# A change to a kernel

A Trainium2 kernel in raw Bass. Each change is traced through the code before it is run; then its result is given, and at the end why.

## The inputs

From the reference program:

~~~python
kernel_name = 'mk_gnn_resnorm_d4_gnn_r8_b9b66f'
~~~

The reference program's inputs, by name, type and shape:

~~~text
x: float32 [6250, 64]
src: int32 [200000]
dst: int32 [200000]
edge_attr_16: float32 [200000, 16]
edge_attr_64: float32 [200000, 64]
L0_gnn_We1: float32 [64, 64]
L0_gnn_be1: float32 [64]
L0_gnn_Wm1: float32 [64, 64]
L0_gnn_bm1: float32 [64]
L0_gnn_eps1: float32 [1]
L0_gnn_gamma1: float32 [64]
L0_gnn_beta1: float32 [64]
L0_gnn_We2: float32 [64, 64]
L0_gnn_be2: float32 [64]
L0_gnn_Wm2: float32 [64, 64]
L0_gnn_bm2: float32 [64]
L0_gnn_eps2: float32 [1]
L0_gnn_gamma2: float32 [64]
L0_gnn_beta2: float32 [64]
L1_gnn_w_i: float32 [64]
L1_gnn_w_j: float32 [64]
L3_gnn_W_e: float32 [16, 64]
L3_gnn_b_e: float32 [64]
L3_gnn_W_gin: float32 [64, 64]
L3_gnn_b_gin: float32 [64]
L3_gnn_gamma: float32 [64]
L3_gnn_beta: float32 [64]
~~~

## The kernel

This version passes the check below. Parts that the changes do not touch are left out, as marked.

~~~python
import concourse.bass as bass
from concourse import mybir
from contextlib import ExitStack
f32 = mybir.dt.float32
bf16 = mybir.dt.bfloat16
i32 = mybir.dt.int32
ALU = mybir.AluOpType
ACT = mybir.ActivationFunctionType
AX = mybir.AxisListType.X
P = 128
W = 80
N = 6250
E = 200000
D = 64
D3 = 16
NT = -(-N // P)
NP = NT * P
LAST = N - (NT - 1) * P
C = 8
GE = C * P
RING = 4
G = -(-E // GE)
G += -G % RING
ROUNDS = G // RING
EP = G * GE
Q = G // 2
PASSES_MAX = -(-(N + 1) // W)
EPS = 1e-5
SLOPE = 0.01
# ... lines 30 to 36 stand in the diff
    if isinstance(value, int) and value <= 0:
        return
    eng.wait_ge(sem, value)
def over_groups(eng, step, tail=None, begin=None, peel_last=False):
    begin = begin or (lambda i: None)
    begin(0)
    for r in range(RING):
        step(0, r)
    with eng.Fori(1, ROUNDS - peel_last) as i:
        begin(i)
        for r in range(RING):
            step(i, r)
    if peel_last:
        begin(ROUNDS - 1)
        for r in range(RING):
            step(ROUNDS - 1, r)
    begin(ROUNDS)
    if tail is not None:
        tail()
class Chain:
    def __init__(self, eng, sem):
        self.eng, self.sem, self.count = eng, sem, 0
    def then(self, instruction):
        instruction.then_inc(self.sem, 1)
        self.count += 1
        self.eng.wait_ge(self.sem, self.count)
def build_program(nc, x, src, src_looked_up, dst, edge16, edge64, We2, be2, Wm2, bm2, eps2, gamma2, beta2,
                  w_i, w_j, W_e, b_e, W_gin, b_gin, gamma3, beta3, out):
    with ExitStack() as ctx:
        def sb(name, shape, dt=f32, where=ctx):
            return where.enter_context(nc.sbuf_tensor(name, shape, dt))
        def sem(name, where=ctx):
            return where.enter_context(nc.semaphore(name))
        bank = [ctx.enter_context(nc.psum_tensor(f"bank{j}", [P, BANK], f32)) for j in range(6)]
        wide = ctx.enter_context(nc.psum_tensor("wide", [P, 2 * BANK], f32))
# ... lines 72 to 74 left out
        ones = sb("ones", [P, P])
        iota0 = sb("iota0", [P, P])
        iota = sb("iota", [P, W])
# ... lines 78 to 85 stand in the diff
        passes = sb("passes", [1, 1], i32)
        node_sum = sb("node_sum", [D + 1, NP + W])
        xn = sb("xn", [P, NT, D])
        out_deg = sb("out_deg", [P, NT])
        rows = sb("rows", [P, 2, NT, D])
# ... lines 91 to 101 left out
        def set_starts(start):
            for k, lag in enumerate(LAGS):
                nc.vector.tensor_copy(start_i[0:1, k, lag:lag + G], start[0:1, :])
        def start_layer():
# ... lines 106 to 111 stand in the diff
            lo_i = sb("lo_i", [Q, 2 * GE], i32, ps)
            byrow = [sb(f"byrow{j}", [Q, 2 * GE], f32, ps) for j in range(3)]
            iota_i = sb("iota_i", [P, P + 1], i32, ps)
# ... lines 115 to 126 left out
            with nc.Block() as block:
                @block.sync
                def _(sp):
                    sp.dma_start(dst_i[:, :], dst.rearrange("(q e) -> q e", q=Q)).then_inc(s_idx, 16)
                    sp.dma_start(src_i[:, :], src.rearrange("(q e) -> q e", q=Q)).then_inc(s_idx, 16)
                    sp.dma_start(xn[:, :, :], x.rearrange("(t p) d -> p t d", p=P)).then_inc(s_w, 16)
# ... lines 133 to 143 left out
                    for h in range(2):
                        at = slice(h * D, (h + 1) * D)
                        sp.dma_start(WeBD[at, at], We2).then_inc(s_w, 16)
                        sp.dma_start(WmBD[at, at], Wm2).then_inc(s_w, 16)
# ... lines 148 to 160 left out
                def _(dve):
# ... lines 162 to 191 left out
                    nc.vector.tensor_reduce(least[:, :], wsq[:, :], AX, ALU.add).then_inc(s_norm, 1)
# ... lines 193 to 242 left out
        S = {n: sem(n) for n in (
            "attr_in", "idx_in", "gathered",
            "x_turned", "a_turned", "a_kept", "e_product", "e_done", "summed", "m_done", "m_product", "msg_done",
            "hot_done", "scattered", "added",
            "hist_done", "moved", "may_gather",
            "v_a", "v_b", "scaled", "keys_done", "masked", "keys_turned", "hot_turned", "hot_kept", "max_found",
# ... lines 249 to 252 left out
        ring_sems = {n: [sem(f"{n}{r}") for r in range(RING)] for n in ("attr_in", "idx_in", "gathered")}
        def gathered_by(layer, i, r):
            chunks = gathered_chunks(layer, r)
            return 16 * (C - chunks) + 16 * chunks * (i + 1)
        def next_pass(layer):
# ... lines 258 to 264 left out
            with nc.Block() as block:
                @block.sync
                def _(sp):
                    for s in S.values():
                        sp.sem_clear(s)
                    for name in ("attr_in", "idx_in"):
                        for s in ring_sems[name]:
                            sp.sem_clear(s)
                @block.gpsimd
                def _(pool):
                    for r, s in enumerate(ring_sems["gathered"]):
                        pool.wait_ge(s, gathered_by(layer, ROUNDS - 1, r))
                    pool.dma_reset()
                    for s in ring_sems["gathered"]:
                        pool.sem_clear(s)
        def edge_loads(layer, idx, attr, attr_dram):
            idx_view = src.rearrange("(i r p c) -> i r p c", r=RING, p=P, c=C)
            attr_view = None if attr is None else attr_dram.rearrange("(i r p c) d -> i r p (c d)", r=RING, p=P, c=C)
            def program(sp, attr_used, after_round=lambda i: None, peel_last=False):
                def step(i, r):
                    if not (isinstance(i, int) and i == 0):
                        sp.wait_ge(ring_sems["gathered"][r], gathered_by(layer, i - 1, r))
                    sp.dma_start(idx[:, r, :], idx_view[i, r]).then_inc(ring_sems["idx_in"][r], 16)
                    if attr is not None:
                        need(sp, attr_used, RING * i + r - (RING - 1))
                        sp.dma_start(attr[:, r, :], attr_view[i, r]).then_inc(ring_sems["attr_in"][r], 16)
                    if r == RING - 1:
                        after_round(i)
                over_groups(sp, step, peel_last=peel_last)
            return program
        def gathers(layer, xg, idx):
            def program(pool, rows_used):
                def step(i, r):
                    pool.wait_ge(ring_sems["idx_in"][r], 16 * (i + 1))
                    need(pool, rows_used, RING * i + r - (RING - 1))
                    pool.sem_inc(S["may_gather"], 1)
                    for c in range(C if isinstance(i, int) and i == 0 else gathered_chunks(layer, r)):
                        nc.gpsimd.indirect_dma_start(xg[:, r, c, 0:D + (layer == 1)], None, table[layer][:, :],
                                                     bass.IndirectOffsetOnAxis(ap=idx[:, r, c:c + 1], axis=0),
                                                     ).then_inc(ring_sems["gathered"][r], 16)
                over_groups(pool, step)
            return program
        def one_hot(hot, i, r, ring=2):
            n = RING * i + r
            col = dst_rel[:, bass.ds(n * C, C)] if not isinstance(n, int) else dst_rel[:, n * C:(n + 1) * C]
            return nc.vector.tensor_tensor(hot[:, r % ring], iota[:, :].unsqueeze(1).to_broadcast([P, C, W]),
                                           col.unsqueeze(2).to_broadcast([P, C, W]), ALU.is_equal)
        class Windows:
            def __init__(self, lag):
                self.lag, self.count = lag, RING if lag == 1 else RING + 1
            def load(self, i):
                at = RING * i
                cols = slice(at, at + self.count) if isinstance(at, int) else bass.ds(at, self.count)
                self.held = nc.values_load_multi_w_load_instructions(
                    start_i[0:1, LAGS.index(self.lag), cols], engines=(mybir.EngineType.DVE,), min_val=0, max_val=NP)[1]
            def of(self, r, lag):
                return bass.ds(self.held[r - lag + self.lag], W)
        PIECE = -(-NT // RING)
        PIECES = [(r * PIECE, min((r + 1) * PIECE, NT)) for r in range(RING)]
# ... lines 324 to 333 stand in the diff
                self.tile_b = sb(f"tile_b{layer}", [P, RE], f32, where)
                self.tile_key = sb(f"tile_key{layer}", [P, RE], bf16, where)
                self.match = sb(f"match{layer}", [P, 2, PIECE, RE], bf16, where)
            def load(self, sp, i):
# ... lines 338 to 346 stand in the diff
                    dve.wait_ge(S["split"], 2 * k + 1)
                    if k < 2:
                        nc.vector.tensor_tensor(rest, from_, split[:, :, k, :], ALU.subtract).then_inc(S["split"], 1)
                        dve.wait_ge(S["split"], 2 * k + 2)
            def keys(self, dve, i):
                k = 3 * (i - 1)
                lo_b, hi_b, tile_b, tile_key = self.lo_b, self.hi_b, self.tile_b, self.tile_key
                dve.wait_ge(S["src_in"], 16 * i)
                nc.vector.tensor_scalar(lo_b[:, :], self.src_b[:, :], P - 1, None, ALU.bitwise_and)
                nc.vector.tensor_scalar(hi_b[:, :], self.src_b[:, :], 7, None, ALU.arith_shift_right).then_inc(S["keys_step"], 1)
                dve.wait_ge(S["keys_step"], k + 1)
                nc.vector.tensor_scalar(tile_b[:, :], hi_b[:, :], 1.0, None, ALU.add).then_inc(S["keys_step"], 1)
                dve.wait_ge(S["keys_step"], k + 2)
                nc.vector.scalar_tensor_tensor(out=tile_key[:, :], in0=lo_b[:, :], scalar=part[:, 0:1], in1=tile_b[:, :],
                                               op0=ALU.is_equal, op1=ALU.mult).then_inc(S["keys_step"], 1)
                dve.wait_ge(S["keys_step"], k + 3)
                dve.sem_inc(S["keys_made"], 1)
            def search(self, dve, i, r):
                q = RING * (i - 1) + r
                need(dve, S["looked"], q - 1)
                for t in range(*PIECES[r]):
                    last = nc.vector.tensor_scalar(self.match[:, r % 2, t - PIECES[r][0], :], self.tile_key[:, :], float(t + 1), None, ALU.is_equal)
                last.then_inc(S["matched"], 1)
            def look(self, pe, i, r):
                q = RING * (i - 1) + r
                pe.wait_ge(S["matched"], q + 1)
                if r == 0:
                    need(pe, S["chosen"], i - 1)
                for t in range(*PIECES[r]):
                    for c in range(self.count):
                        last = nc.tensor.matmul(self.at[c], self.match[:, r % 2, t - PIECES[r][0], c * P:(c + 1) * P],
                                                self.split[:, t].rearrange("p k d -> p (k d)"), start=(t == 0 and c % 2 == 0), stop=(t == NT - 1),
                                                skip_group_check=True)
                last.then_inc(S["looked"], 1)
            def choose(self, dve, i, xg):
                dve.wait_ge(S["looked"], RING * i)
                need(dve, S[self.reader], RING * i)
# ... lines 384 to 391 stand in the diff
        with ExitStack() as ls:
            xg = sb("xg", [P, RING, C, D], f32, ls)
            idx = sb("idx", [P, RING, C], i32, ls)
# ... lines 395 to 399 left out
            msg = sb("msg", [P, 2, C, D], f32, ls)
            hot = sb("hot", [P, 2, C, W], f32, ls)
            lo_hot = sb("lo_hot", [P, 2, C, P], bf16, ls)
            hi_hot = sb("hi_hot", [P, 2, C, NT], bf16, ls)
            pA, pE, pM, pG = bank[0], bank[1], bank[2], bank[3]
            pX = [bank[4], bank[5]]
            pH = wide
            lookup = Lookup(0, ls, "x_turned", [wide[:, BANK:2 * BANK]])
            with nc.Fori(0, npasses):
                with nc.Block() as block:
                    load = edge_loads(0, idx, attr, edge64)
                    gather = gathers(0, xg, idx)
                    @block.sync
                    def _(sp):
                        lookup.load(sp, 1)
                        load(sp, S["a_turned"], lambda i: lookup.load(sp, i + 2) if ahead(i) else None, peel_last=True)
# ... lines 416 to 419 left out
                    def _(pe):
# ... lines 421 to 435 left out
                        def step(i, r):
                            n, b = RING * i + r, r % 2
                            first = isinstance(n, int) and n == 0
                            pe.wait_ge(ring_sems["attr_in"][r], 16 * (i + 1))
# ... lines 440 to 443 left out
                            pe.wait_ge(ring_sems["gathered"][r], gathered_by(0, i, r))
                            need(pe, S["chosen"], i)
                            need(pe, S["m_done"], n - 1)
                            for j in range(4):
                                last = nc.tensor.transpose(pX[b][:, j * P:(j + 1) * P],
                                                           xg[:, r, 2 * j:2 * j + 2, :].rearrange("p c d -> p (c d)"), ident[:, :])
# ... lines 450 to 462 left out
                            if ahead(i):
                                lookup.look(pe, i + 1, r)
                        def tail():
                            message(G - 1, 1)
                            scatter(G - 1, 1)
                        pe.wait_ge(S["split"], 5)
                        over_groups(pe, step, tail, peel_last=True)
                    @block.scalar
                    def _(act):
                        def messages(n, b):
                            act.wait_ge(S["m_product"], n + 1)
                            need(act, S["scattered"], n - 1)
                            nc.scalar.activation(msg[:, b].rearrange("p c d -> p (c d)"), pM[:, :], ACT.Silu).then_inc(S["msg_done"], 1)
                        def step(i, r):
# ... lines 477 to 480 left out
                            if not (isinstance(n, int) and n == 0):
# ... lines 482 to 484 left out
                            nc.scalar.activation(eaT[:, :], pE[:, :], ACT.Silu, bias=be_col[:, 0:1]).then_inc(S["e_done"], 1)
                        over_groups(act, step, lambda: messages(G - 1, 1))
                    @block.vector
# ... lines 488 to 494 stand in the diff
                        def add(n, r):
                            at = windows.of(r, 1)
                            dve.wait_ge(S["scattered"], n + 1)
                            need(dve, S["added"], n)
                            nc.vector.tensor_tensor(node_sum[0:D, at], node_sum[0:D, at], pG[0:D, 0:W], ALU.add).then_inc(S["added"], 1)
                        def step(i, r):
                            n, b = RING * i + r, r % 2
                            cols = bass.ds(n * C, C) if not isinstance(n, int) else slice(n * C, (n + 1) * C)
                            if ahead(i):
                                lookup.search(dve, i + 1, r)
                            if r == 0 and not (isinstance(i, int) and i == 0):
                                lookup.choose(dve, i, xg)
                            need(dve, S["scattered"], n - 1)
                            one_hot(hot, i, r).then_inc(S["hot_done"], 1)
                            need(dve, S["hist_done"], n - 1)
                            nc.vector.tensor_tensor(lo_hot[:, b], iota0[:, :].unsqueeze(1).to_broadcast([P, C, P]),
                                                    src_lo[:, cols].unsqueeze(2).to_broadcast([P, C, P]), ALU.is_equal)
                            nc.vector.tensor_tensor(hi_hot[:, b], iota0[:, 0:NT].unsqueeze(1).to_broadcast([P, C, NT]),
                                                    src_hi[:, cols].unsqueeze(2).to_broadcast([P, C, NT]), ALU.is_equal).then_inc(S["keys_done"], 1)
                            if ahead(i) and r == RING - 1:
                                lookup.keys(dve, i + 2)
                            if r == 0:
                                windows.load(i)
                            if not (isinstance(n, int) and n == 0):
# ... lines 519 to 522 left out
                            nc.vector.tensor_tensor(sumT[:, :], pX[b][:, :], eaT[:, :], ALU.add).then_inc(S["summed"], 1)
                            dve.wait_ge(S["summed"], n + 1)
                            need(dve, S["m_product"], n - 1)
# ... lines 526 to 531 stand in the diff
                for t in range(t0, min(t0 + per, NT)):
                    last = nc.tensor.transpose(bank[j % 2][:, (t - t0) * features:(t - t0 + 1) * features],
                                               node_sum[0:features, t * P:(t + 1) * P], ident[0:features, 0:features])
                last.then_inc(s_turn, 1)
        def read_tiles(dve, features, per, s_turn, s_used, use):
            for j, t0 in enumerate(range(0, NT, per)):
                dve.wait_ge(s_turn, j + 1)
                k = min(per, NT - t0)
                view = bank[j % 2][:, 0:k * features].rearrange("p (t f) -> p t f", f=features)
# ... lines 541 to 546 left out
        class LayerNorm:
            def __init__(self, y, where):
                self.y = y
                self.centred, self.squared, self.var, self.root, self.own = (sem("ln_" + n, where) for n in (
                    "centred", "squared", "var", "root", "own"))
            def vector(self, dve, done):
                chain = Chain(dve, self.own)
                for a, z in HALVES:
                    y, mean = self.y[:, a:z, :], stat[:, 0, a:z]
                    chain.then(nc.vector.tensor_reduce(mean, y, AX, ALU.add))
                    chain.then(nc.vector.tensor_scalar(mean, mean, 1.0 / D, None, ALU.mult))
                    nc.vector.tensor_tensor(y, y, mean.unsqueeze(2).to_broadcast([P, z - a, D]), ALU.subtract).then_inc(self.centred, 1)
                for h, (a, z) in enumerate(HALVES):
                    var = stat[:, 1, a:z]
                    dve.wait_ge(self.squared, h + 1)
                    chain.then(nc.vector.tensor_reduce(var, rows[:, 1, a:z, :], AX, ALU.add))
                    nc.vector.tensor_scalar(var, var, 1.0 / D, EPS, ALU.mult, ALU.add).then_inc(self.var, 1)
                for h, (a, z) in enumerate(HALVES):
# ... lines 565 to 567 left out
                    done(h, a, z, nc.vector.tensor_tensor(xn[:, a:z, :], self.y[:, a:z, :],
                                                          var.unsqueeze(2).to_broadcast([P, z - a, D]), ALU.mult))
            def scalar(self, act):
                for h, (a, z) in enumerate(HALVES):
                    act.wait_ge(self.centred, h + 1)
                    nc.scalar.square(rows[:, 1, a:z, :], self.y[:, a:z, :]).then_inc(self.squared, 1)
# ... lines 574 to 581 left out
        def clear_sums(pool, s_turn, banks):
            pool.wait_ge(s_turn, banks)
            nc.gpsimd.memset(node_sum[:, :], 0.0)
        with ExitStack() as ls:
            s_v, s_turn, s_used, s_o, s_part, s_total, s_var, s_std, s_xn, s_copied, s_key, s_ready, s_store = (
                sem("n0_" + n, ls) for n in ("v", "turn", "used", "o", "part", "total", "var", "std", "xn", "copied", "key",
                                             "ready", "store"))
# ... lines 589 to 594 stand in the diff
                tot = sb("tot", [P, 8], f32, ns)
                eps1 = sb("eps1", [P, 1], f32, ns)
                scale = sb("scale", [P, D], f32, ns)
                shift = sb("shift", [P, D], f32, ns)
                y = rows[:, 0]
                norm0 = LayerNorm(y, ns)
                with nc.Block() as block:
                    @block.tensor
                    def _(pe):
                        transposes(pe, D, 8, s_turn, s_used)
                        pe.wait_ge(s_part, 2)
                        nc.tensor.matmul(bank[2][:, 0:2], ones[:, :], parts[:, :], start=True, stop=True).then_inc(s_total, 1)
# ... lines 607 to 612 left out
                    def _(act):
                        act.wait_ge(s_o, 1)
                        nc.scalar.activation(rows[:, 1].rearrange("p t d -> p (t d)"), y.rearrange("p t d -> p (t d)"), ACT.Square,
                                             accum_out=parts[:, 1:2]).then_inc(s_part, 1)
# ... lines 617 to 619 left out
                        for h, (a, z) in enumerate(HALVES):
                            act.wait_ge(s_xn, h + 1)
                            nc.scalar.copy(keyed[:, a:z, 0:D], xn[:, a:z, :]).then_inc(s_copied, 1)
                    @block.sync
                    def _(sp):
                        sp.wait_ge(s_copied, 2)
                        store_halves(sp, table[1], keyed, s_ready, s_store)
                    @block.vector
                    def _(dve):
# ... lines 629 to 631 left out
                        read_tiles(dve, D, 8, s_turn, s_used, lambda a, z, v: nc.vector.scalar_tensor_tensor(
                            out=y[:, a:z, :], in0=xn[:, a:z, :], scalar=eps1[:, 0:1], in1=v, op0=ALU.mult, op1=ALU.add))
# ... lines 634 to 636 left out
                        nc.vector.tensor_reduce(parts[:, 0:1], y.rearrange("p t d -> p (t d)"), AX, ALU.add).then_inc(s_part, 1)
                        start_layer()
                        dve.wait_ge(s_total, 1)
                        chain.then(nc.vector.tensor_scalar(tot[:, 0:2], bank[2][:, 0:2], 1.0 / (N * D), None, ALU.mult))
# ... lines 641 to 650 left out
                        chain.then(nc.vector.tensor_tensor(y, y, xn[:, :, :], ALU.add))
                        chain.then(nc.vector.scalar_tensor_tensor(out=y, in0=y, scalar=0.0, in1=xn[:, :, :], op0=ALU.max, op1=ALU.add))
                        norm0.vector(dve, lambda h, a, z, last: last.then_inc(s_xn, 1))
                        for h, (a, z) in enumerate(HALVES):
                            dve.wait_ge(s_xn, h + 1)
                            chain.then(nc.vector.tensor_tensor(y[:, a:z, :], xn[:, a:z, :],
# ... lines 657 to 666 stand in the diff
            tops = sb("tops", [W, 2], f32, ls)
            top = sb("top", [W, 1], f32, ls)
            topD = sb("topD", [W, W], f32, ls)
# ... lines 670 to 673 left out
            picked = sb("picked", [W, 2, W], f32, ls)
            cols2 = sb("cols2", [W, 2], f32, ls)
            ea = sb("ea", [P, C], f32, ls)
# ... lines 677 to 683 stand in the diff
            with nc.Fori(0, npasses):
                with nc.Block() as block:
                    load = edge_loads(1, idx, None, None)
                    gather = gathers(1, xg, idx)
                    @block.sync
                    def _(sp):
                        def windows_si(i):
                            if not (isinstance(i, int) and i == 0):
                                return
                            sp.wait_ge(S["si_kept"], 1)
# ... lines 694 to 700 stand in the diff
                    def reached(n, lag):
                        return not (isinstance(n, int) and n < lag)
                    @block.tensor
                    def _(pe):
# ... lines 705 to 717 left out
                        def scatter(n, r):
                            pe.wait_ge(S["msg_done"], n + 1)
                            need(pe, S["added"], n)
                            for c in range(C):
                                last = nc.tensor.matmul(pG[0:D + 1, 0:W], msg[:, r % 2, c, :], hot[:, r, c, :], start=(c == 0), stop=(c == C - 1))
# ... lines 723 to 727 left out
                        def step(i, r):
# ... lines 729 to 733 left out
                            for c in range(C):
                                last = nc.tensor.transpose(pO[0:W, c * P:(c + 1) * P], hot[:, r, c, :], ident[:, :])
                            last.then_inc(S["hot_turned"], 1)
                            if reached(n, 2):
                                look_up(n - 2, r % 2)
                            if reached(n, 1):
# ... lines 740 to 745 stand in the diff
                            spread_max(G - 1)
                            scatter(G - 2, (G - 2) % RING)
                            look_up(G - 1, 1)
# ... lines 749 to 755 stand in the diff
                            act.wait_ge(S["factor_in"], n + 1)
                            need(act, S["scaled"], n)
                            nc.scalar.activation(fac[:, :], drop[:, :], ACT.Exp).then_inc(S["factor_done"], 1)
                            act.wait_ge(S["exp_in"], n + 1)
                            need(act, S["msg_done"], n)
# ... lines 761 to 767 stand in the diff
                            n = RING * i + r
                            keep_rows(i, r)
                            if reached(n, 2):
                                exps(n - 2)
                            act.wait_ge(S["hot_done"], n + 1)
                            act.wait_ge(S["rows_kept"], n + 1)
                            need(act, S["keys_turned"], n)
                            for c in range(C):
                                last = nc.scalar.activation(mask[:, c, :], hot[:, r, c, :], ACT.Copy, scale=kept[:, r, c, D:D + 1])
# ... lines 777 to 782 left out
                        def tail():
                            exps(G - 2)
                            exps(G - 1)
                        over_groups(act, step, tail)
                    @block.vector
                    def _(dve):
                        windows = Windows(3)
                        def scores(n, at):
                            k = 6 * n
                            dve.wait_ge(S["max_spread"], n + 1)
                            if isinstance(n, int) and n == 0:
                                dve.wait_ge(S["si_in"], 16)
                            nc.vector.tensor_tensor(sc[:, 0, :], max_row[:, at], si_all[:, at], ALU.add).then_inc(S["v_a"], 1)
                            nc.vector.tensor_tensor(picked[:, 0, :], si_all[0:W, at], ident[0:W, 0:W], ALU.mult)
                            dve.wait_ge(S["v_a"], k + 1)
                            nc.vector.tensor_tensor(max_row[:, at], max_row[:, at], pR[:, 0:W], ALU.max).then_inc(S["v_b"], 1)
                            dve.wait_ge(S["v_b"], n + 1)
                            nc.vector.tensor_tensor(sc[:, 1, :], max_row[:, at], si_all[:, at], ALU.add).then_inc(S["v_a"], 1)
# ... lines 801 to 810 left out
                            nc.vector.tensor_reduce(cols2[:, :], picked[:, :, :], AX, ALU.add).then_inc(S["cols_done"], 1)
# ... lines 812 to 822 left out
                        def messages(n, r, at):
                            dve.wait_ge(S["factor_done"], n + 1)
                            need(dve, S["added"], n)
                            nc.vector.tensor_tensor(node_sum[:, at], node_sum[:, at], fac[:, :],
# ... lines 827 to 829 left out
                            nc.vector.tensor_copy(msg[:, r % 2, :, D], ex[:, :])
                            nc.vector.tensor_tensor(msg[:, r % 2, :, 0:D], kept[:, r, :, 0:D], ex[:, :].unsqueeze(2).to_broadcast([P, C, D]),
                                                    ALU.mult).then_inc(S["msg_done"], 1)
                        def maxima(n):
                            dve.wait_ge(S["keys_turned"], n + 1)
                            for h in range(2):
                                last = nc.vector.tensor_reduce(tops[:, h:h + 1], pK[h][0:W, :], AX, ALU.max)
# ... lines 837 to 842 left out
                        def add(n, at):
                            dve.wait_ge(S["scattered"], n + 1)
                            dve.wait_ge(S["scaled"], n + 1)
                            nc.vector.tensor_tensor(node_sum[:, at], node_sum[:, at],
# ... lines 847 to 854 stand in the diff
                                maxima(n - 1)
                            if reached(n, 3):
                                add(n - 3, windows.of(r, 3))
# ... lines 858 to 863 stand in the diff
                            maxima(G - 1)
                            exponents(G - 2, (G - 2) % RING)
                            messages(G - 2, (G - 2) % RING, windows.of(0, 2))
                            add(G - 2, windows.of(1, 3))
                            scores(G - 1, windows.of(1, 2))
                            exponents(G - 1, (G - 1) % RING)
                            messages(G - 1, (G - 1) % RING, windows.of(1, 2))
                            add(G - 1, windows.of(2, 3))
                        nc.vector.tensor_tensor(rows[:, 0], xn[:, :, :], over_tiles(vec["w_i"][:, :]), ALU.mult).then_inc(S["si_prod"], 1)
                        dve.wait_ge(S["si_prod"], 1)
                        nc.vector.tensor_reduce(stat[:, 2, :], rows[:, 0], AX, ALU.add).then_inc(S["si_prod"], 1)
                        dve.wait_ge(S["si_prod"], 2)
# ... lines 876 to 882 stand in the diff
                "n1_v", "n1_turn", "n1_used", "n1_deg", "n1_root", "n1_xn", "n1_table", "n1_store"))
            y = rows[:, 0]
            norm1 = LayerNorm(y, ls)
            xg2 = sb("xg2", [P, RING, C, D + 1])
            with nc.Block() as block:
# ... lines 888 to 900 left out
                def _(sp):
                    store_halves(sp, table[2], rows[:, 1], s_table, s_store)
                @block.vector
                def _(dve):
                    chain = Chain(dve, s_v)
                    def use(a, z, v):
# ... lines 907 to 909 left out
                        return nc.vector.scalar_tensor_tensor(out=y[:, a:z, :], in0=y[:, a:z, :], scalar=0.0, in1=xn[:, a:z, :],
# ... lines 911 to 918 left out
                    for h, (a, z) in enumerate(HALVES):
                        dve.wait_ge(s_xn, h + 1)
                        nc.vector.tensor_tensor(rows[:, 1, a:z, :], xn[:, a:z, :], stat[:, 4, a:z].unsqueeze(2).to_broadcast([P, z - a, D]),
                                                ALU.mult).then_inc(s_table, 1)
        with ExitStack() as ls:
            xg = xg2
            idx = sb("idx2", [P, RING, C], i32, ls)
            hot = sb("hot2", [P, 2, C, W], f32, ls)
            pG2 = [bank[0], bank[1]]
            lookup = Lookup(2, ls, "scattered", [wide[:, 0:BANK], wide[:, BANK:2 * BANK], bank[5]])
            with nc.Fori(0, npasses):
                with nc.Block() as block:
                    load = edge_loads(2, idx, None, None)
                    gather = gathers(2, xg, idx)
                    @block.sync
                    def _(sp):
                        lookup.load(sp, 1)
                        load(sp, None, lambda i: lookup.load(sp, i + 2) if ahead(i) else None, peel_last=True)
# ... lines 937 to 940 left out
                    def _(pe):
                        def step(i, r):
                            n, b = RING * i + r, r % 2
                            pe.wait_ge(ring_sems["gathered"][r], gathered_by(2, i, r))
                            need(pe, S["chosen"], i)
                            pe.wait_ge(S["hot_done"], n + 1)
                            need(pe, S["added"], n - 1)
                            for c in range(C):
                                last = nc.tensor.matmul(pG2[b][0:D + 1, 0:W], xg[:, r, c, :], hot[:, b, c, :], start=(c == 0), stop=(c == C - 1))
                            last.then_inc(S["scattered"], 1)
                            if ahead(i):
                                lookup.look(pe, i + 1, r)
                        pe.wait_ge(S["split"], 5)
                        over_groups(pe, step, peel_last=True)
                    @block.vector
# ... lines 956 to 962 stand in the diff
                        def add(n, r):
                            at = windows.of(r, 1)
                            dve.wait_ge(S["scattered"], n + 1)
                            need(dve, S["added"], n)
                            nc.vector.tensor_tensor(node_sum[:, at], node_sum[:, at], pG2[(r - 1) % 2][0:D + 1, 0:W],
                                                    ALU.add).then_inc(S["added"], 1)
                        def step(i, r):
                            n, b = RING * i + r, r % 2
                            first = isinstance(i, int) and i == 0
                            if ahead(i):
                                lookup.search(dve, i + 1, r)
                            if r == 0 and not first:
                                lookup.choose(dve, i, xg)
                            need(dve, S["scattered"], n - 1)
                            one_hot(hot, i, r).then_inc(S["hot_done"], 1)
                            if ahead(i) and r == RING - 1:
                                lookup.keys(dve, i + 2)
                            if r == 0:
                                windows.load(i)
                            if not (isinstance(n, int) and n == 0):
                                add(n - 1, r)
                        over_groups(dve, step, lambda: add(G - 1, 0), last_window, peel_last=True)
                next_pass(2)
        with ExitStack() as ls:
# ... lines 987 to 989 left out
            y = rows[:, 0]
            norm2 = LayerNorm(y, ls)
            in_deg = stat[:, 3, :]
            with nc.Block() as block:
                @block.tensor
                def _(pe):
                    transposes(pe, D + 1, 7, s_turn, s_used)
                    for j, t0 in enumerate(range(0, NT, 4)):
# ... lines 998 to 1000 left out
                        for t in tiles:
                            last = nc.tensor.transpose(bank[2 + j % 2][0:D, (t - t0) * P:(t - t0 + 1) * P], xn[:, t, :], ident[:, :])
# ... lines 1003 to 1007 left out
                def _(act):
# ... lines 1009 to 1011 left out
                    for j, t0 in enumerate(range(0, NT, 4)):
                        act.wait_ge(s_xturn, j + 1)
                        cols = slice(t0 * P, min(t0 + 4, NT) * P)
                        nc.scalar.copy(node_sum[0:D, cols], bank[2 + j % 2][0:D, 0:cols.stop - cols.start]).then_inc(s_xkept, 1)
# ... lines 1016 to 1037 left out
        with ExitStack() as ls:
            xg = sb("xg3", [P, RING, C, D], f32, ls)
# ... lines 1040 to 1042 left out
            msg = sb("msg3", [P, 2, C, D], f32, ls)
            hot = sb("hot3", [P, 2, C, W], f32, ls)
            pA, pG = bank[0], bank[1]
            pE = [bank[2], bank[3]]
            lookup = Lookup(3, ls, "summed", [wide[:, 0:BANK], wide[:, BANK:2 * BANK]])
            with nc.Fori(0, npasses):
                with nc.Block() as block:
                    load = edge_loads(3, idx, attr, edge16)
                    gather = gathers(3, xg, idx)
                    @block.sync
                    def _(sp):
                        lookup.load(sp, 1)
                        load(sp, S["a_turned"], lambda i: lookup.load(sp, i + 2) if ahead(i) else None, peel_last=True)
# ... lines 1056 to 1059 left out
                    def _(pe):
                        def scatter(n, b):
# ... lines 1062 to 1064 left out
                            for c in range(C):
                                last = nc.tensor.matmul(pG[0:D, 0:W], msg[:, b, c, :], hot[:, b, c, :], start=(c == 0), stop=(c == C - 1))
                            last.then_inc(S["scattered"], 1)
                        def step(i, r):
                            n, b = RING * i + r, r % 2
                            pe.wait_ge(ring_sems["attr_in"][r], 16 * (i + 1))
                            need(pe, S["a_kept"], n)
                            nc.tensor.transpose(pA[:, 0:P], attr[:, r, :], ident[:, :]).then_inc(S["a_turned"], 1)
                            if not (isinstance(n, int) and n == 0):
# ... lines 1074 to 1077 left out
                            if ahead(i):
                                lookup.look(pe, i + 1, r)
                        pe.wait_ge(S["split"], 5)
                        over_groups(pe, step, lambda: scatter(G - 1, 1), peel_last=True)
                    @block.scalar
                    def _(act):
                        def step(i, r):
# ... lines 1085 to 1089 left out
                            nc.scalar.activation(msg[:, b].rearrange("p c d -> p (c d)"), msg[:, b].rearrange("p c d -> p (c d)"),
                                                 ACT.Relu).then_inc(S["msg_done"], 1)
                        over_groups(act, step)
                    @block.vector
# ... lines 1094 to 1100 stand in the diff
                        def add(n, r):
                            at = windows.of(r, 1)
                            dve.wait_ge(S["scattered"], n + 1)
                            need(dve, S["added"], n)
                            nc.vector.tensor_tensor(node_sum[0:D, at], node_sum[0:D, at], pG[0:D, 0:W], ALU.add).then_inc(S["added"], 1)
                        def step(i, r):
                            n = RING * i + r
                            first = isinstance(i, int) and i == 0
                            if ahead(i):
                                lookup.search(dve, i + 1, r)
                            if r == 0 and not first:
                                lookup.choose(dve, i, xg)
                            need(dve, S["scattered"], n - 1)
                            one_hot(hot, i, r).then_inc(S["hot_done"], 1)
                            dve.wait_ge(ring_sems["gathered"][r], gathered_by(3, i, r))
                            need(dve, S["chosen"], i)
                            dve.wait_ge(S["e_product"], n + 1)
                            nc.vector.tensor_tensor(msg[:, r % 2].rearrange("p c d -> p (c d)"), pE[r % 2][:, :],
                                                    xg[:, r].rearrange("p c d -> p (c d)"), ALU.add).then_inc(S["summed"], 1)
                            if ahead(i) and r == RING - 1:
                                lookup.keys(dve, i + 2)
                            if r == 0:
                                windows.load(i)
                            if not (isinstance(n, int) and n == 0):
                                add(n - 1, r)
                        over_groups(dve, step, lambda: add(G - 1, 0), last_window, peel_last=True)
                next_pass(3)
        with ExitStack() as ls:
            (s_v, s_h, s_hused, s_part, s_total, s_var, s_std, s_xn, s_out) = (sem(n, ls) for n in (
                "n3_v", "n3_h", "n3_hused", "n3_part", "n3_total", "n3_var", "n3_std", "n3_xn", "n3_out"))
            norm3 = LayerNorm(rows[:, 0], ls)
# ... lines 1132 to 1135 left out
            y, z = rows[:, 0], rows[:, 1]
            by_feature = y.rearrange("p t d -> p d t")
            z_by_feature = z.rearrange("p t d -> p d t")
            with nc.Block() as block:
                @block.tensor
                def _(pe):
# ... lines 1142 to 1148 left out
                    nc.tensor.matmul(bank[4][:, 0:D], ones[:, :], part_sum[:, :], start=True, stop=True).then_inc(s_total, 1)
                    pe.wait_ge(s_part, 2)
                    nc.tensor.matmul(bank[5][:, 0:D], ones[:, :], part_sum[:, :], start=True, stop=True).then_inc(s_total, 1)
# ... lines 1152 to 1157 left out
                def _(sp):
                    full = NT - 1
                    for h, (a, z) in enumerate(HALVES):
                        sp.wait_ge(s_xn, h + 1)
                        z = min(z, full)
                        sp.dma_start(out[a * P:z * P, :].rearrange("(t p) d -> p t d", p=P), xn[:, a:z, :]).then_inc(s_out, 16)
                    sp.dma_start(out[full * P:N, :], xn[0:LAST, full, :]).then_inc(s_out, 16)
                    sp.wait_ge(s_out, 48)
                @block.vector
                def _(dve):
# ... lines 1168 to 1175 left out
                    nc.vector.tensor_reduce(part_sum[:, :], by_feature, AX, ALU.add).then_inc(s_part, 1)
# ... lines 1177 to 1181 left out
                    nc.vector.tensor_reduce(part_sum[:, :], z_by_feature, AX, ALU.add).then_inc(s_part, 1)
                    dve.wait_ge(s_total, 2)
                    nc.vector.tensor_scalar(var[:, :], bank[5][:, 0:D], 1.0 / N, EPS, ALU.mult, ALU.add).then_inc(s_var, 1)
# ... lines 1185 to 1219 left out
~~~

## The check

Each version is built for the chip and then run in the instruction-level simulator with its race detector on. The run must end, and the outputs must be finite and agree with the reference within bounds. A version can fail by a data race, a semaphore race, a deadlock, NaN or inf, wrong values, a read of memory that it has not written, or a refusal by the build. The simulator fills memory that was never written with NaN and refuses most reads of bytes that still belong to an earlier tile.

## Change 1, to the kernel above

~~~diff
--- before.py
+++ after.py
@@ -30,7 +30,7 @@
 ALPHA_TOTAL = 1.0 + 1.0 / 2.0 + 1.0 / 3.0
 BANK = 512
 LOOKED = ((0, C - 1), (1, C - 1), (2, C - 1), (3, C - 1), (0, C - 2))
-LOOKED_UP = (1, 0, 5, 4)
+LOOKED_UP = (1, 2, 5, 4)
 def gathered_chunks(layer, r):
     return C - sum(1 for at, _ in LOOKED[:LOOKED_UP[layer]] if at == r)
 def need(eng, sem, value):
@@ -78,8 +78,6 @@
         part = sb("part", [P, 1])
         real = sb("real", [P, 1])
         dst_rel = sb("dst_rel", [P, G * C])
-        src_lo = sb("src_lo", [P, G * C])
-        src_hi = sb("src_hi", [P, G * C])
         start0 = sb("start0", [1, G])
         start_f = sb("start_f", [1, G])
         start_i = sb("start_i", [1, 2, G + 2 * RING], i32)
@@ -106,6 +104,9 @@
             nc.vector.tensor_copy(iota[:, :], iota0[:, 0:W])
             nc.vector.tensor_copy(start_f[0:1, :], start0[0:1, :])
             set_starts(start0)
+        hist = ExitStack()
+        src_lo = sb("src_lo", [P, G * C], f32, hist)
+        src_hi = sb("src_hi", [P, G * C], f32, hist)
         with ExitStack() as ps:
             dst_i = sb("dst_i", [Q, 2 * GE], i32, ps)
             src_i = sb("src_i", [Q, 2 * GE], i32, ps)
@@ -324,10 +325,11 @@
         class Lookup:
             def __init__(self, layer, where, reader, banks):
                 self.count, self.reader = LOOKED_UP[layer], reader
+                self.width = F = D + (layer == 1)
                 self.edges = RE = self.count * P
-                self.at = [banks[k // 2][:, (k % 2) * 3 * D:(k % 2 + 1) * 3 * D] for k in range(self.count)]
+                self.at = [banks[k // 2][:, (k % 2) * 3 * F:(k % 2 + 1) * 3 * F] for k in range(self.count)]
                 self.banks = banks
-                self.split = sb(f"split{layer}", [P, NT, 3, D], bf16, where)
+                self.split = sb(f"split{layer}", [P, NT, 3, F], bf16, where)
                 self.src_b = sb(f"src_b{layer}", [P, RE], i32, where)
                 self.lo_b = sb(f"lo_b{layer}", [P, RE], i32, where)
                 self.hi_b = sb(f"hi_b{layer}", [P, RE], i32, where)
@@ -338,9 +340,8 @@
                 need(sp, S["keys_made"], i - 1)
                 rounds = src_looked_up.rearrange("(i e) -> i e", e=len(LOOKED) * P)
                 sp.dma_start(self.src_b[:, :], rounds[i][0:self.edges].partition_broadcast(P)).then_inc(S["src_in"], 16)
-            def split_rows(self, dve, table_sb):
+            def split_rows(self, dve, table_sb, rest):
                 split = self.split
-                rest = rows[:, 0]
                 for k in range(3):
                     from_ = table_sb if k == 0 else rest
                     nc.vector.tensor_copy(split[:, :, k, :], from_).then_inc(S["split"], 1)
@@ -384,8 +385,8 @@
                 for k in range(0, self.count, 2):
                     r, c = LOOKED[k]
                     n = 2 if (r + 1, c) in LOOKED[:self.count] else 1
-                    parts = self.banks[k // 2][:, 0:n * 3 * D].rearrange("p (s k d) -> p s d k", s=n, k=3)
-                    last = nc.vector.tensor_reduce(xg[:, r:r + n, c, 0:D], parts, AX, ALU.add)
+                    parts = self.banks[k // 2][:, 0:n * 3 * self.width].rearrange("p (s k d) -> p s d k", s=n, k=3)
+                    last = nc.vector.tensor_reduce(xg[:, r:r + n, c, 0:self.width], parts, AX, ALU.add)
                 last.then_inc(S["chosen"], 1)
         def ahead(i):
             return not (isinstance(i, int) and i == ROUNDS - 1)
@@ -488,7 +489,7 @@
                     def _(dve):
                         windows = Windows(1)
                         lookup.keys(dve, 1)
-                        lookup.split_rows(dve, xn[:, :, :])
+                        lookup.split_rows(dve, xn[:, :, :], rows[:, 0])
                         def last_window(i):
                             if isinstance(i, int) and i == ROUNDS:
                                 windows.load(i)
@@ -526,6 +527,7 @@
                             nc.vector.tensor_scalar(mT[:, b, :], sumT[:, :], 0.0, None, ALU.max).then_inc(S["m_done"], 1)
                         over_groups(dve, step, lambda: add(G - 1, 0), last_window, peel_last=True)
                 next_pass(0)
+        hist.close()
         def transposes(pe, features, per, s_turn, s_used):
             for j, t0 in enumerate(range(0, NT, per)):
                 need(pe, s_used, j - 1)
@@ -589,6 +591,7 @@
             max_row = sb("max_row", [P, NP + W], f32, ls)
             si_all = sb("si_all", [P, NP + W], f32, ls)
             si_tiles = sb("si_tiles", [NT, P], f32, ls)
+            lookup = Lookup(1, ls, "rows_kept", [bank[5]])
             with ExitStack() as ns:
                 keyed = sb("keyed", [P, NT, D + 1], f32, ns)
                 parts = sb("parts", [P, 2], f32, ns)
@@ -657,10 +660,17 @@
                                                                vec["w_j"][:, :].unsqueeze(1).to_broadcast([P, z - a, D]), ALU.mult))
                             chain.then(nc.vector.tensor_reduce(stat[:, 2, a:z], y[:, a:z, :], AX, ALU.add))
                             nc.vector.tensor_scalar(keyed[:, a:z, D], stat[:, 2, a:z], least[:, 0:1], None, ALU.subtract).then_inc(s_ready, 1)
+                        dve.wait_ge(s_ready, 2)
+                        dve.wait_ge(s_copied, 2)
+                        lookup.split_rows(dve, keyed[:, :, :], rows[:, :].rearrange("p k t d -> p (k t d)")[:, 0:NT * (D + 1)]
+                                          .rearrange("p (t f) -> p t f", f=D + 1))
             xg = sb("xg1", [P, RING, C, D + 1], f32, ls)
             idx = sb("idx1", [P, RING, C], i32, ls)
-            hot = sb("hot1", [P, RING, C, W], f32, ls)
-            kept = sb("kept", [P, RING, C, D + 1], f32, ls)
+            room = [rows[:, k].rearrange("p t d -> p (t d)") for k in range(2)]
+            KEPT = RING * C * (D + 1)
+            hot = room[0][:, 0:RING * C * W].rearrange("p (r c w) -> p r c w", r=RING, c=C)
+            kept = room[1][:, 0:KEPT].rearrange("p (r c f) -> p r c f", r=RING, c=C)
+            msg = room[1][:, KEPT:KEPT + 2 * C * (D + 1)].rearrange("p (b c f) -> p b c f", b=2, c=C)
             key = kept[:, :, :, D]
             mask = sb("mask", [P, C, W], f32, ls)
             hotT = sb("hotT", [W, 2, C * P], f32, ls)
@@ -677,7 +687,6 @@
             eb = sb("eb", [P, C], f32, ls)
             ec = sb("ec", [P, C], f32, ls)
             ex = sb("ex", [P, C], f32, ls)
-            msg = sb("msg1", [P, 2, C, D + 1], f32, ls)
             pO = wide
             pK = [bank[0], bank[1]]
             pR, pL, pG = bank[2], bank[3], bank[4]
@@ -694,7 +703,12 @@
                             sp.dma_start(si_row.rearrange("(t p) -> t p", p=P), si_tiles[:, :]).then_inc(S["si_out"], 16)
                             sp.wait_ge(S["si_out"], 16)
                             sp.dma_start(si_all[:, 0:NP], si_row.partition_broadcast(P)).then_inc(S["si_in"], 16)
-                        load(sp, None, windows_si)
+                        lookup.load(sp, 1)
+                        def after_round(i):
+                            windows_si(i)
+                            if ahead(i):
+                                lookup.load(sp, i + 2)
+                        load(sp, None, after_round, peel_last=True)
                     @block.gpsimd
                     def _(pool):
                         gather(pool, S["rows_kept"])
@@ -740,6 +754,8 @@
                                 spread_max(n - 1)
                             if reached(n, 2):
                                 scatter(n - 2, (r - 2) % RING)
+                            if ahead(i):
+                                lookup.look(pe, i + 1, r)
                         def tail():
                             turn_keys(G - 1)
                             look_up(G - 2, 0)
@@ -749,7 +765,8 @@
                             scatter(G - 1, (G - 1) % RING)
                         pe.wait_ge(S["si_ready"], 1)
                         nc.tensor.transpose(bank[5][0:NT, 0:P], stat[:, 2, :], ident[:, :]).then_inc(S["si_turned"], 1)
-                        over_groups(pe, step, tail)
+                        pe.wait_ge(S["si_kept"], 1)
+                        over_groups(pe, step, tail, peel_last=True)
                     @block.scalar
                     def _(act):
                         def exps(n):
@@ -761,7 +778,8 @@
                             nc.scalar.activation(ex[:, :], ec[:, :], ACT.Exp).then_inc(S["exp_done"], 1)
                         def keep_rows(i, r):
                             n = RING * i + r
-                            act.wait_ge(ring_sems["gathered"][r], 16 * C * (i + 1))
+                            act.wait_ge(ring_sems["gathered"][r], gathered_by(1, i, r))
+                            need(act, S["chosen"], i)
                             need(act, S["msg_done"], n - 3)
                             nc.scalar.copy(kept[:, r].rearrange("p c d -> p (c d)"), xg[:, r].rearrange("p c d -> p (c d)")).then_inc(S["rows_kept"], 1)
                         def step(i, r):
@@ -847,8 +865,14 @@
                                                     pG[0:D + 1, 0:W], ALU.add).then_inc(S["added"], 1)
                         def step(i, r):
                             n = RING * i + r
+                            if ahead(i):
+                                lookup.search(dve, i + 1, r)
+                            if r == 0 and not (isinstance(i, int) and i == 0):
+                                lookup.choose(dve, i, xg)
                             need(dve, S["scattered"], n - 3)
                             one_hot(hot, i, r, RING).then_inc(S["hot_done"], 1)
+                            if r == 0:
+                                windows.load(i)
                             if reached(n, 2):
                                 scores(n - 2, windows.of(r, 2))
                             if reached(n, 1):
@@ -858,6 +882,8 @@
                             if reached(n, 2):
                                 exponents(n - 2, (r - 2) % RING)
                                 messages(n - 2, (r - 2) % RING, windows.of(r, 2))
+                            if ahead(i) and r == RING - 1:
+                                lookup.keys(dve, i + 2)
                         def tail():
                             add(G - 3, windows.of(0, 3))
                             scores(G - 2, windows.of(0, 2))
@@ -876,7 +902,11 @@
                         nc.vector.tensor_scalar(stat[:, 2, :], stat[:, 2, :], least[:, 0:1], None, ALU.add).then_inc(S["si_ready"], 1)
                         dve.wait_ge(S["si_turned"], 1)
                         nc.vector.tensor_copy(si_tiles[:, :], bank[5][0:NT, 0:P]).then_inc(S["si_kept"], 1)
-                        over_groups(dve, step, tail, windows.load)
+                        lookup.keys(dve, 1)
+                        def last_window(i):
+                            if isinstance(i, int) and i == ROUNDS:
+                                windows.load(i)
+                        over_groups(dve, step, tail, last_window, peel_last=True)
                 next_pass(1)
         with ExitStack() as ls:
             s_v, s_turn, s_used, s_deg, s_root, s_xn, s_table, s_store = (sem(n, ls) for n in (
@@ -956,7 +986,7 @@
                     def _(dve):
                         windows = Windows(1)
                         lookup.keys(dve, 1)
-                        lookup.split_rows(dve, rows[:, 1])
+                        lookup.split_rows(dve, rows[:, 1], rows[:, 0])
                         def last_window(i):
                             if isinstance(i, int) and i == ROUNDS:
                                 windows.load(i)
@@ -1094,7 +1124,7 @@
                     def _(dve):
                         windows = Windows(1)
                         lookup.keys(dve, 1)
-                        lookup.split_rows(dve, rows[:, 1])
+                        lookup.split_rows(dve, rows[:, 1], rows[:, 0])
                         def last_window(i):
                             if isinstance(i, int) and i == ROUNDS:
                                 windows.load(i)
~~~

### Trace

1. The hunks in order.
   - `LOOKED_UP` for layer 1 goes from 0 to 2.
   - `src_lo` and `src_hi` move to stack `hist`, closed after layer 0.
   - `Lookup` gets `width` F = 65 for layer 1: `at`, `split`, and the reduce in `choose`.
   - `split_rows` takes `rest` as an argument; layers 0, 2 and 3 pass `rows[:, 0]`.
   - `Lookup(1, ls, "rows_kept", [bank[5]])` is made before `ns`, and its split is filled from `keyed` in the norm block.
   - `hot`, `kept`, `msg` become views of `rows`.
   - SP gains `lookup.load`, PE gains `look` and a wait on `si_kept`, ACT waits on `gathered_by` and `chosen`, DVE gains `search`, `choose`, `keys`, and `windows.load` moves.

2. Counts of gathers. `LOOKED[:2]` is (0,7),(1,7), so `gathered_chunks(1, r)` is 7, 7, 8, 8. Round 0 issues all 8, later rounds 7 for r = 0, 1. `gathered_by(1,0,0)` = 16+112 = 128 and `gathered_by(1,1,0)` = 240, which is 128+112. ACT, SP and `next_pass` use this formula. The counts agree.

3. Lifetime of `src_lo`. The printed readers are `lo_hot` and `hi_hot` in layer 0, and `hist.close()` follows `next_pass(0)`. No printed later line reads them. Could a free out of order matter? By `hist.close()`, `ps` and layer 0's `ls` are closed and no tensor has been placed on `ctx` after `src_hi`, so nothing is freed out of order.

4. Views of `rows`. NT = 49, so each half holds 3136 elements. `hot` takes 4·8·80 = 2560. `kept` takes 4·8·65 = 2080 and `msg` 2·8·65 = 1040, together 3120. All fit without overlap. Does the si product collide? DVE writes `rows[:, 0]`, reduces it, and does `dve.wait_ge(S["si_prod"], 2)` before any `one_hot`. ACT writes `kept` only in the other half. Later, norm1 uses `rows` as scratch. The views are disjoint where it counts.

5. The split of `keyed`. `rest` is 49·65 = 3185 elements, so it covers `rows[:, 0]` and 49 elements of `rows[:, 1]`. Is either half still being read? `stat[:, 2, a:z]` is reduced from `y` through `chain.then`, which waits; the variance reduce of `rows[:, 1]` also went through the chain. `keyed` is complete only after the ACT copies and the D column: `dve.wait_ge(s_ready, 2)` and `dve.wait_ge(s_copied, 2)`. The DMA of `store_halves` only reads `keyed`. Inside, `split` counts 1 to 5, each read after its wait, the last being `2 * k + 1` = 5. The counter started from the clear in `next_pass(0)`.

6. Why does PE not wait on `split` in layer 1? DVE has waited for 5 inside the earlier block, and the loop's block follows it. Later passes clear `S`, but `split1` is in `ls` and stays intact; no wait on the counter is left in the loop. `keyed` is freed, but it is not read again.

7. PSUM. `at[0]` = bank 5 columns 0:195, `at[1]` = 195:390, below 512. `start` is set only for t = 0, c = 0. The Trainium skill's PSUM page says a first matmul clears bits over the whole bank and a later one without the flag overwrites where the bit is clear, so c = 1 overwrites stale data and then accumulates. Both cover the same partitions. Is the earlier si content of bank 5 still being read? PE waits `S["si_kept"]`, incremented by the DVE copy out of bank 5, before `over_groups`.

8. Bank 5 across rounds. `look(1)` in round 0 gives `looked` = 4. `choose(1)` waits for 4, reads 390 columns, raises `chosen` to 1. `look(2, 0)` needs `chosen` ≥ 1. In the last peeled round, `ahead(48)` is false, so `look` stops at 48, and `choose(48)` waits for 192. PE writes and DVE reads therefore alternate.

9. `choose` output: `xg[:, 0:2, 7, 0:65]`, input rearranged to [P, 2, 65, 3], shapes agreeing. Who else touches it? ACT read the previous round; `need(dve, S["rows_kept"], 4*i)` orders that, and ACT's round-0 read waited for all gathers. Later gathers write c = 0..6 for r = 0, 1. ACT reads only after `need(act, S["chosen"], i)`. Column D comes from `keyed` column D, so the key is supplied too.

10. SP order. `lookup.load(sp, 1)` comes first; after round 0, `windows_si(0)` waits for `si_kept`, then `load(2)` needs `keys_made` ≥ 1. DVE makes `keys(1)` right after the si copy. Round i loads i+2, up to 49 at i = 47; `keys(49)` waits for `src_in` = 784 = 16·49. Counts match, and the row index bound is the one layers 2 and 3 use. The padding of `src_looked_up` is in unseen code.

11. Deadlock on DVE step n (r = 0), which waits `looked` = n, thus PE step n−1 whole. That step's `spread_max(n-2)` needs `maxima(n-2)`, done in DVE step n−1. Its `scatter(n-3)` needs `msg_done` n−2, from `messages(n-3)` in DVE step n−1, and `added` n−3, reached there by `add(n-4)`. `turn_keys(n-2)` is fed by ACT's mask in its step n−2. `rows_kept` = n needs ACT `keep_rows` at n−1, which needs `msg_done` n−4 and the chosen value of the round before. No edge returns to DVE step n on the printed lines; parts of `turn_keys` and `look_up` are left out.

12. `search` at n needs `looked` n−1, that is PE step n−2, an even older one. `match` has two slots, so n overwrites n−2's slot after that read. `keys(i+2)` overwrites `tile_key` behind the four searches of i+1 on the same engine, ordered by its waits on `keys_step`, whose increments sit on DVE instructions issued after those searches; each link inside it waits on `keys_step` too.

13. `windows.load(i)` now sits after `one_hot` at r = 0, before `scores`, `add` and `messages`, the first users of `windows.of`. `last_window` loads for ROUNDS before the tail, whose offsets are unchanged. Operands are int or symbolic as `Windows.load` handles both.

14. Operands and space. `look` multiplies bf16 match [128,128] by bf16 split [128,195] into fp32. The new lookup takes 19110 for split, 4096 and 512 for keys, 13312 for match, about 37 KB; `src_lo`/`src_hi` (12544) and the old `hot`, `kept`, `msg` (22720) go, so the net growth is near 1.8 KB in the loop. During `ns`, `keyed` of 12740 sits beside it while the later loop tensors are not yet allocated. A full total cannot be formed.

15. Values. Three bf16 parts give roughly fp32 precision, and one-hot products add nothing else provided pad rows of `keyed` are finite; layer norm with `EPS` on pad rows keeps them so. The riskiest access is `choose` writing `xg` and reading bank 5; it is closed by the waits on `looked`, `rows_kept` and `chosen`. No fault stands on the printed lines, so a pass is forecast, with residual doubt in unseen lines and memory.

Verdict before the run: it passes the check (chance of passing: 82 in 100).

### Result

The version passed the check.

## Why change 1 passed

A near version failed with a data race:

~~~text
RaceCondition: Single-core race (core 0)
READ(keyed) without proper synchronization with prior op WRITE(keyed) which is Activation instruction #608, but this READ is only synchronized with Activation instructions through #607.
Prior Instruction I-2177 : ACT TensorCopy wait:S[n0_xn]>=1 out=[dt.float32@keyed_set:[[3185, 128], [65, 25], [1, 64]]] in=[dt.float32@xn_set:[[3136, 128], [1, 1600]]]  update:S[n0_copied]++1
Current Instruction I-2279 : DVE TensorCopy wait:S[n0_ready]>=2 out=[dt.bfloat16@split1_set:[[9555, 128], [195, 49], [1, 65]]] in=[dt.float32@keyed_set:[[3185, 128], [1, 3185]]]  update:S[split]++1
~~~

From that version to this one:

~~~diff
--- before.py
+++ after.py
@@ -662,4 +662,5 @@
                             nc.vector.tensor_scalar(keyed[:, a:z, D], stat[:, 2, a:z], least[:, 0:1], None, ALU.subtract).then_inc(s_ready, 1)
                         dve.wait_ge(s_ready, 2)
+                        dve.wait_ge(s_copied, 2)
                         lookup.split_rows(dve, keyed[:, :, :], rows[:, :].rearrange("p k t d -> p (k t d)")[:, 0:NT * (D + 1)]
                                           .rearrange("p (t f) -> p t f", f=D + 1))
~~~

The change makes DVE read `keyed` in the norm block, and `keyed` has two writers. DVE writes column D and raises `s_ready`. ACT writes columns 0 to 63 with `nc.scalar.copy(keyed[:, a:z, 0:D], xn[:, a:z, :]).then_inc(s_copied, 1)`, once per half. The first copy in `split_rows` reads all 65 columns of all 49 tiles, so it needs both writers finished.

`dve.wait_ge(s_ready, 2)` covers only DVE's own column. ACT's copies wait on `s_xn`, as DVE's key computation does, so the two run side by side and nothing in `s_ready` speaks for ACT. `dve.wait_ge(s_copied, 2)` covers both ACT halves.

The near version lacks exactly that line. Its message names the pair: I-2177, the ACT copy that waits `n0_xn` >= 1 and writes 25 tiles of 64 columns, and I-2279, the DVE copy into `split1` that waits only `n0_ready` >= 2 and reads 3185 elements. The reader was synchronized with ACT only through #607, and the write is #608. The deciding rule comes from the code and the message: a read needs synchronization with each engine that writes the bytes.

On a chip. No chip run of this version is shown, and a pass in the simulator leaves that open.

The trace in hindsight. The forecast was right, and step 5 decided it: it named ACT's copies and the D column as separate writers of `keyed` and quoted both waits. The near run confirms that the second is needed.

Recounted: 3185 − 3136 = 49, 2080 + 1040 = 3120, 128 + 112 = 240 and 16·49 = 784.

Step 11 rested on left-out parts of `turn_keys` and `look_up`; step 10 on the unseen padding of `src_looked_up`; step 14 formed no total; step 15 on pad rows of `keyed` being finite. The pass settles these doubts for the simulator and the build: no deadlock, space enough, values within bounds.

To carry over. When a change adds a reader of a buffer that several engines fill in parts, list each writing engine and check that the reader is synchronized with each, for instance by a wait on a count from it, through the last part that it writes.
